# GpSimd node pass: order of the residual add, the statistics waits and the normalisation, with a shared [P, 1] go buffer

A Trainium2 kernel in raw Bass, reviewed for correctness before it was run.

## The reference

~~~python
import numpy as np
import jax
import jax.numpy as jnp
def _softmax(x, axis=-1):
    return jax.nn.softmax(x, axis=axis)
def _gelu(x):
    return jax.nn.gelu(x, approximate=True)
def _silu(x):
    return jax.nn.silu(x)
def _sigmoid(x):
    return jax.nn.sigmoid(x)
def _layernorm(x, axis=-1, eps=1e-05):
    m = jnp.mean(x, axis=axis, keepdims=True)
    v = jnp.var(x, axis=axis, keepdims=True)
    return (x - m) / jnp.sqrt(v + eps)
def _scatter_add(tgt, idx, src, axis=0):
    return tgt.at[idx].add(src)
def _segment_sum(src, seg, n):
    return jax.ops.segment_sum(src, seg, n)
kernel_name = 'mk_gnn_preln_d2_gnn_r64_d02b62'
def setup_inputs(seed: int=0):
    np.random.seed(seed)
    _w = jnp.asarray
    def _rec_inputs():
        import jax
        import jax.numpy as jnp
        _gk = jax.random.key(seed)
        x = -0.000202 + 1 * jax.random.normal(jax.random.fold_in(_gk, 1), (50000, 128), jnp.float32)
        src = jax.random.randint(jax.random.fold_in(_gk, 2), (25000,), 0, 50000, jnp.int32)
        dst = jnp.minimum((50000 * jax.random.uniform(jax.random.fold_in(_gk, 3), (25000,)) ** 2.0).astype(jnp.int32), 49999)
        _o = jnp.argsort(dst, stable=True)
        src = src[_o]
        dst = dst[_o]
        edge_attr_128 = -5.16925e-05 + 1.00005 * jax.random.normal(jax.random.fold_in(_gk, 11), (25000, 128), jnp.float32)
        return (x, src, dst, edge_attr_128)
    x, src, dst, edge_attr_128 = _rec_inputs()
    def _L0_gnn_setup():
        import jax, jax.numpy as jnp
        import numpy as np
        N, E, F = (50000, 12500, 128)
        DELTA = 1.0
        EPS = 1e-05
        def _pna_forward(x, edge_index, W_pre, b_pre, W_post, b_post, W_lin, b_lin):
            src, dst = (edge_index[0], edge_index[1])
            n = x.shape[0]
            h = jnp.concatenate([x[dst], x[src]], axis=-1)
            m = h @ W_pre.T + b_pre
            deg = jax.ops.segment_sum(jnp.ones((m.shape[0],), m.dtype), dst, num_segments=n)
            deg_c = jnp.maximum(deg, 1.0)[:, None]
            has_edge = (deg > 0)[:, None]
            mx = jax.ops.segment_max(m, dst, num_segments=n)
            mx = jnp.where(has_edge, mx, 0.0)
            mn = jax.ops.segment_min(m, dst, num_segments=n)
            mn = jnp.where(has_edge, mn, 0.0)
            s1 = jax.ops.segment_sum(m, dst, num_segments=n)
            s2 = jax.ops.segment_sum(m * m, dst, num_segments=n)
            mean = s1 / deg_c
            var = s2 / deg_c - mean * mean
            std = jnp.sqrt(jax.nn.relu(var) + EPS)
            agg = jnp.concatenate([mx, mn, mean, std], axis=-1)
            log_deg = jnp.log(deg_c + 1.0)
            amp = log_deg / DELTA
            att = DELTA / log_deg
            scaled = jnp.concatenate([agg, agg * amp, agg * att], axis=-1)
            out = jnp.concatenate([x, scaled], axis=-1) @ W_post.T + b_post
            return out @ W_lin.T + b_lin
        key = jax.random.key(seed)
        ks = jax.random.split(key, 6)
        x = jax.random.normal(ks[0], (N, F), dtype=jnp.float32)
        edge_index = jax.random.randint(ks[1], (2, E), 0, N, dtype=jnp.int32)
        W_pre = jax.random.normal(ks[2], (F, 2 * F), dtype=jnp.float32) * (2 * F) ** (-0.5)
        b_pre = jnp.zeros((F,), jnp.float32)
        W_post = jax.random.normal(ks[3], (F, 13 * F), dtype=jnp.float32) * (13 * F) ** (-0.5)
        b_post = jnp.zeros((F,), jnp.float32)
        W_lin = jax.random.normal(ks[4], (F, F), dtype=jnp.float32) * F ** (-0.5)
        b_lin = jnp.zeros((F,), jnp.float32)
        return {'x': x, 'edge_index': edge_index, 'W_pre': W_pre, 'b_pre': b_pre, 'W_post': W_post, 'b_post': b_post, 'W_lin': W_lin, 'b_lin': b_lin}
    _L0_gnn_all = _L0_gnn_setup()
    _L0_gnn_in = {k: v for k, v in _L0_gnn_all.items() if k in ('W_pre', 'b_pre', 'W_post', 'b_post', 'W_lin', 'b_lin')}
    del _L0_gnn_all
    def _L1_gnn_setup():
        import jax, jax.numpy as jnp
        import numpy as np
        N_NODES = 50000
        N_EDGES = 12500
        F_X = 128
        F_E = 128
        HID = 256
        F_OUT = 128
        key = jax.random.key(seed)
        k1, k2, k3, k4, k5 = jax.random.split(key, 5)
        x = jax.random.normal(k1, (N_NODES, F_X), dtype=jnp.float32)
        edge_index = jax.random.randint(k2, (2, N_EDGES), 0, N_NODES, dtype=jnp.int64)
        edge_attr = jax.random.normal(k3, (N_EDGES, F_E), dtype=jnp.float32)
        din = F_X + F_E
        W1 = jax.random.normal(k4, (din, HID), dtype=jnp.float32) * (1.0 / np.sqrt(din))
        b1 = jnp.zeros((HID,), dtype=jnp.float32)
        W2 = jax.random.normal(k5, (HID, F_OUT), dtype=jnp.float32) * (1.0 / np.sqrt(HID))
        b2 = jnp.zeros((F_OUT,), dtype=jnp.float32)
        return {'x': x, 'edge_index': edge_index, 'edge_attr': edge_attr, 'W1': W1, 'b1': b1, 'W2': W2, 'b2': b2}
    _L1_gnn_all = _L1_gnn_setup()
    _L1_gnn_in = {k: v for k, v in _L1_gnn_all.items() if k in ('W1', 'b1', 'W2', 'b2')}
    del _L1_gnn_all
    return {'x': x, 'src': src, 'dst': dst, 'edge_attr_128': edge_attr_128, 'L0_gnn_W_pre': _L0_gnn_in['W_pre'], 'L0_gnn_b_pre': _L0_gnn_in['b_pre'], 'L0_gnn_W_post': _L0_gnn_in['W_post'], 'L0_gnn_b_post': _L0_gnn_in['b_post'], 'L0_gnn_W_lin': _L0_gnn_in['W_lin'], 'L0_gnn_b_lin': _L0_gnn_in['b_lin'], 'L1_gnn_W1': _L1_gnn_in['W1'], 'L1_gnn_b1': _L1_gnn_in['b1'], 'L1_gnn_W2': _L1_gnn_in['W2'], 'L1_gnn_b2': _L1_gnn_in['b2']}
def reference(x, src, dst, edge_attr_128, L0_gnn_W_pre, L0_gnn_b_pre, L0_gnn_W_post, L0_gnn_b_post, L0_gnn_W_lin, L0_gnn_b_lin, L1_gnn_W1, L1_gnn_b1, L1_gnn_W2, L1_gnn_b2):
    import jax
    import jax.numpy as jnp
    def _L0_gnn_ref(x, edge_index, W_pre, b_pre, W_post, b_post, W_lin, b_lin):
        import jax, jax.numpy as jnp
        import numpy as np
        N, E, F = (50000, 12500, 128)
        DELTA = 1.0
        EPS = 1e-05
        def _pna_forward(x, edge_index, W_pre, b_pre, W_post, b_post, W_lin, b_lin):
            src, dst = (edge_index[0], edge_index[1])
            n = x.shape[0]
            h = jnp.concatenate([x[dst], x[src]], axis=-1)
            m = h @ W_pre.T + b_pre
            deg = jax.ops.segment_sum(jnp.ones((m.shape[0],), m.dtype), dst, num_segments=n)
            deg_c = jnp.maximum(deg, 1.0)[:, None]
            has_edge = (deg > 0)[:, None]
            mx = jax.ops.segment_max(m, dst, num_segments=n)
            mx = jnp.where(has_edge, mx, 0.0)
            mn = jax.ops.segment_min(m, dst, num_segments=n)
            mn = jnp.where(has_edge, mn, 0.0)
            s1 = jax.ops.segment_sum(m, dst, num_segments=n)
            s2 = jax.ops.segment_sum(m * m, dst, num_segments=n)
            mean = s1 / deg_c
            var = s2 / deg_c - mean * mean
            std = jnp.sqrt(jax.nn.relu(var) + EPS)
            agg = jnp.concatenate([mx, mn, mean, std], axis=-1)
            log_deg = jnp.log(deg_c + 1.0)
            amp = log_deg / DELTA
            att = DELTA / log_deg
            scaled = jnp.concatenate([agg, agg * amp, agg * att], axis=-1)
            out = jnp.concatenate([x, scaled], axis=-1) @ W_post.T + b_post
            return out @ W_lin.T + b_lin
        return _pna_forward(x, edge_index, W_pre, b_pre, W_post, b_post, W_lin, b_lin)
    def _L1_gnn_ref(x, edge_index, edge_attr, W1, b1, W2, b2):
        import jax, jax.numpy as jnp
        import numpy as np
        N_NODES = 50000
        N_EDGES = 12500
        F_X = 128
        F_E = 128
        HID = 256
        F_OUT = 128
        num_nodes = x.shape[0]
        dst = edge_index[1]
        sums = jax.ops.segment_sum(edge_attr, dst, num_segments=num_nodes)
        ones = jnp.ones((edge_attr.shape[0],), dtype=edge_attr.dtype)
        counts = jax.ops.segment_sum(ones, dst, num_segments=num_nodes)
        agg = sums / jnp.maximum(counts, 1.0)[:, None]
        node_inputs = jnp.concatenate([x, agg], axis=-1)
        h = jax.nn.relu(node_inputs @ W1 + b1)
        return h @ W2 + b2
    edge_index = jnp.stack([src, dst])
    h = jnp.maximum(_layernorm(x, axis=-1), 0.0)
    x = x + _L0_gnn_ref(h, edge_index, L0_gnn_W_pre, L0_gnn_b_pre, L0_gnn_W_post, L0_gnn_b_post, L0_gnn_W_lin, L0_gnn_b_lin)
    h = jnp.maximum(_layernorm(x, axis=-1), 0.0)
    x = x + _L1_gnn_ref(h, edge_index, edge_attr_128, L1_gnn_W1, L1_gnn_b1, L1_gnn_W2, L1_gnn_b2)
    return x
_drawn_inputs = setup_inputs
def setup_inputs(seed=0):
    import zlib
    import numpy as np
    out = dict(_drawn_inputs(seed))
    spreads = {'L0_gnn_b_pre': (0.0, 0.1),
     'L0_gnn_b_post': (0.0, 0.1),
     'L0_gnn_b_lin': (0.0, 0.1),
     'L1_gnn_b1': (0.0, 0.1),
     'L1_gnn_b2': (0.0, 0.1)}
    factors = {}
    for name, (base, spread) in spreads.items():
        noise = np.random.default_rng([zlib.crc32(name.encode()), seed]).standard_normal(out[name].shape)
        drawn = base * np.exp(spread * noise) if base else spread * noise
        out[name] = jnp.asarray(drawn.astype(out[name].dtype))
    for name, factor in factors.items():
        out[name] = (out[name] * factor).astype(out[name].dtype)
    return out
~~~

## The kernel before

This version passed the check below.

Parts that the change does not touch are left out, as marked.

~~~python
import math
import concourse.bass as bass
from concourse import mybir
ALU = mybir.AluOpType
ACT = mybir.ActivationFunctionType
F32 = mybir.dt.float32
BF16 = mybir.dt.bfloat16
F32R = mybir.dt.float32r
I32 = mybir.dt.int32
P = 128
TILES = 4
CHUNK = P * TILES
LN_EPS = 1e-5
STD_EPS = 1e-5
FAR = 1 << 20
RESET = -3.0e38
AGGS = 4
SCALERS = 3
MX, MN, ME, SD = range(AGGS)
def build(nc, x, src, dst, edge_attr, w_pre, b_pre, w_post, b_post, w_lin, b_lin, w1, b1, w2, b2, out):
    N, F = x.shape
    E = src.shape[0]
    HID = w1.shape[1]
    assert F == P and HID == 2 * P and N >= CHUNK and N < FAR
    NODE_CHUNKS = -(-N // CHUNK)
    EDGE_CHUNKS = -(-E // CHUNK)
    ROWS = 2 * EDGE_CHUNKS
    RW = 2 * P
    FULL_ROWS = E // RW
    REST = E - FULL_ROWS * RW
    assert ROWS <= P and 5 * ROWS <= CHUNK and FULL_ROWS == ROWS - 1 and REST > 0
    LAST_EDGE_ROWS = E - (EDGE_CHUNKS - 1) * CHUNK
    keep_row = nc.dram_tensor("keep_row", [ROWS * RW], BF16, kind="Internal").ap()
    reset_row = nc.dram_tensor("reset_row", [ROWS * RW], BF16, kind="Internal").ap()
    lift_row = nc.dram_tensor("lift_row", [ROWS * RW], BF16, kind="Internal").ap()
    inv_row = nc.dram_tensor("inv_row", [ROWS * RW], F32, kind="Internal").ap()
    def sb(name, shape, dt=F32):
        return nc.alloc_sbuf_tensor(name, shape, dt)
    bank = [nc.alloc_psum_tensor(f"bank{i}", [P, CHUNK], F32) for i in range(8)]
# ... lines 40 to 42 left out
    def sem(name):
        if name not in sems:
            sems[name] = nc.alloc_semaphore(name)
# ... lines 46 to 61 left out
    w1_hi = sb("w1_hi", [P, 2, HID], F32R)
    w1_lo = sb("w1_lo", [P, 2, HID], F32R)
    w2_sb = sb("w2_sb", [P, 2, P])
    w1_attr = sb("w1_attr", [P, HID])
    b1_col = sb("b1_col", [P, 2])
    b_pre_col = sb("b_pre_col", [P, 1])
    b_post_col = sb("b_post_col", [P, 1])
    b_post_wide = sb("b_post_wide", [P, P])
    b_lin_all = sb("b_lin_all", [P, P])
    b2_all = sb("b2_all", [P, TILES, P])
    edge_const = sb("edge_const", [P, TILES, P])
    lone_const = sb("lone_const", [P, TILES, P])
    lone_std = sb("lone_std", [P, SCALERS, P])
    eps_col = sb("eps_col", [P, 1])
    PAIR, LOW = 64, 32
    ones = sb("ones", [PAIR, P], F32R)
    b2_hi = sb("b2_hi", [PAIR, CHUNK], F32R)
    b2_rows = sb("b2_rows", [PAIR, CHUNK], F32R)
    hd = sb("hd", [P, 2, TILES, P])
    hd_flat = hd[:].rearrange("p b j f -> p (b j f)")
    dst_i = hd_flat[:, 0:RW + 2].bitcast(I32)
    dst_f = hd_flat[:, RW + 2:2 * RW + 4]
    src_i = hd_flat[:, 2 * RW + 4:3 * RW + 4].bitcast(I32)
    runs = sb("runs", [P, 5, 2, CHUNK])
    work = runs[:, 0:4].rearrange("p q b (n w) -> p (q b n) w", w=RW)
    pos_i = work[:, 15, :].bitcast(I32)
    first = work[:, 0, :]
    final = work[:, 1, :]
    pos1 = work[:, 2, :]
    start_mark = work[:, 3, :]
    start_scan = work[:, 4, :]
    seg_start = work[:, 5, :]
    row_max = sb("row_max", [1, P])
    row_carry = sb("row_carry", [1, P])
    carry_col = sb("carry_col", [P, 1])
    count = work[:, 6, :]
    inv_count = sb("inv_count", [P, RW])
    keep_sb = sb("keep_sb", [P, RW], BF16)
    reset_sb = sb("reset_sb", [P, RW], BF16)
    lift_sb = sb("lift_sb", [P, RW], BF16)
    far_sb = work[:, 7, :]
    far_diff = work[:, 8, :]
    far_pick = work[:, 9, :]
    to_turn = work[:, 10:15, :]
    index = sb("index", [P, 3, ROWS, 2], I32)
    scale = sb("scale", [P, 2, ROWS, 2])
    nx1 = sb("nx1", [P, 2, TILES, P])
    nx1b = runs[:, 0:2].rearrange("p q b (j f) -> p (q b) j f", f=P)
    nh2 = sb("nh2", [P, 2, TILES, P])
    nh2t = sb("nh2t", [P, 2, CHUNK], F32R)
    nut = sb("nut", [P, 2, 2, CHUNK])
    nh2l = sb("nh2l", [P, 2, CHUNK], F32R)
    nout = sb("nout", [P, 2, TILES, P])
    nbn1 = sb("nbn1", [P, 2, TILES, 6])
    nmv1 = sb("nmv1", [P, 4, TILES, 2])
    nsd1 = sb("nsd1", [P, 2, TILES])
    nrs1 = sb("nrs1", [P, 4, TILES])
    nms1 = sb("nms1", [P, 4, 1])
    nbn2 = sb("nbn2", [P, 2, TILES, 6])
    nmv2 = sb("nmv2", [P, 2, TILES, 2])
    nsd2 = sb("nsd2", [P, 2, TILES])
    nrs2 = sb("nrs2", [P, 2, TILES])
    nms2 = sb("nms2", [P, 2, TILES])
    xs = sb("xs", [P, 4, TILES, P])
    nx = xs
    xd = sb("xd", [P, 4, TILES, P])
    w_post_sb = xd[:].rearrange("p s j f -> p (s j f)")[:, 0:13 * P]
    xdc = sb("xdc", [P, 2, TILES, P])
    nxc = xdc
    keep = sb("keep", [P, 4, CHUNK], BF16)
    reset = sb("reset", [P, 4, CHUNK], BF16)
    lift = sb("lift", [P, 4, CHUNK], BF16)
    inv = sb("inv", [P, 4, CHUNK])
    idx = sb("idx", [P, 4, 2, TILES], I32)
    stats_go = sb("stats_go", [P, 1])
    gather_go = sb("gather_go", [P, 1])
    oidx = sb("oidx", [P, 4, TILES], I32)
    amp_att = sb("amp_att", [P, 4, 2, TILES])
    bn1 = sb("bn1", [P, 2, 2 * TILES, 6])
    mv1 = sb("mv1", [P, 2, 2 * TILES, 2])
    sd1 = sb("sd1", [P, 2, 2 * TILES])
    rs1 = sb("rs1", [P, 2, 2 * TILES])
    ms1 = sb("ms1", [P, 2, 2 * TILES])
    hs = sb("hs", [P, 2, TILES, P])
    nh = hs
    hst = sb("hst", [P, 2, CHUNK])
    nht = hst
    hdt = sb("hdt", [P, 2, CHUNK], F32R)
    hdl = sb("hdl", [P, 2, CHUNK], F32R)
    bsq = sb("bsq", [P, 2, CHUNK])
    run_max, run_min, run_sum, run_sq, run_attr = (runs[:, q] for q in range(5))
    w1_sb = run_attr.rearrange("p b (k h) -> p (b k) h", h=HID)[:, 0:2, :]
    mean_b = sb("mean_b", [P, CHUNK])
    mean_b2 = sb("mean_b2", [P, CHUNK])
    var = sb("var", [P, CHUNK])
    whole = sb("whole", [P, 2, CHUNK])
    agg_hi = sb("agg_hi", [P, 2, AGGS - 1, CHUNK], F32R)
    agg_lo = sb("agg_lo", [P, 2, AGGS - 1, CHUNK], F32R)
    agg_sd = sb("agg_sd", [P, 2, CHUNK])
    attr_mean = sb("attr_mean", [P, 2, CHUNK])
    part = sb("part", [P, 2, P])
    part2 = sb("part2", [P, 2, P])
    x1 = nx1
    bn2 = sb("bn2", [P, 2, TILES, 6])
    mv2 = sb("mv2", [P, 2, TILES, 2])
    sd2 = sb("sd2", [P, 2, TILES])
    rs2 = sb("rs2", [P, 2, TILES])
    ms2 = sb("ms2", [P, 2, TILES])
    h2 = nh2
    h2t = nh2t
    h2l = nh2l
    ut = nut
    eout = nout
    NU, EU = 4, 4
    N_LO, N_HI, N_LOOP = -6, NODE_CHUNKS + 3, 6
    N_LOOPS = (NODE_CHUNKS - 7 - N_LOOP) // NU
    E_LO, E_HI, E_LOOP = -4, EDGE_CHUNKS + 2, 4
    E_LOOPS = (EDGE_CHUNKS - 5 - E_LOOP) // EU
    TURNS = 4
    def run_passes(eng, node_step, edge_step, first_step=N_LO):
        for k in range(first_step, N_LOOP):
            node_step(k, 0)
        with eng.Fori(0, N_LOOPS) as i:
            for u in range(NU):
                node_step(N_LOOP + u, i)
        for k in range(N_LOOP + N_LOOPS * NU, N_HI):
            node_step(k, 0)
            if E_LO <= k - N_HI + 1 < 0:
                edge_step(k - N_HI + 1, 0)
        for k in range(0, E_LOOP):
            edge_step(k, 0)
        with eng.Fori(0, E_LOOPS) as i:
            for u in range(EU):
                edge_step(E_LOOP + u, i)
        for k in range(E_LOOP + E_LOOPS * EU, E_HI):
            edge_step(k, 0)
    def node(c):
        return 0 <= c < NODE_CHUNKS
    def edge(c):
        return 0 <= c < EDGE_CHUNKS
    def node_rows(ap, c, i):
        base = min(c * CHUNK, N - CHUNK) + i * (NU * CHUNK)
        return ap[bass.ds(base, CHUNK), :].rearrange("(p j) f -> p j f", j=TILES)
    with nc.Block() as block:
        @block.sync
        def _(sp):
            sp.wait_ge(sem("pad_written"), 1)
            e = sem("edge_list_in")
            d = dst.tensor
            sp.dma_start(dst_i[0:1, 1:RW + 2], bass.AP(tensor=d, offset=0, ap=[[RW + 1, 1], [1, RW + 1]])).then_inc(e, 16)
            sp.dma_start(dst_i[1:FULL_ROWS, :],
# ... lines 213 to 231 left out
            r = sem("rows_out")
            def node_step(k, i):
                if k == 0:
                    sp.wait_ge(sem("masks_done"), 1)
                    sp.dma_start(keep_row.rearrange("(r w) -> r w", w=RW), keep_sb[0:ROWS, :]).then_inc(r, 16)
                    sp.dma_start(reset_row.rearrange("(r w) -> r w", w=RW), reset_sb[0:ROWS, :]).then_inc(r, 16)
                    sp.dma_start(lift_row.rearrange("(r w) -> r w", w=RW), lift_sb[0:ROWS, :]).then_inc(r, 16)
                    sp.dma_start(inv_row.rearrange("(r w) -> r w", w=RW), inv_count[0:ROWS, :]).then_inc(r, 16)
                c = k + 6
                if node(c):
                    if c >= 4:
                        sp.wait_ge(sem("n_norm1"), c - 3 + NU * i)
                        sp.wait_ge(sem("n_norm1_act"), c - 3 + NU * i)
                        sp.wait_ge(sem("n_norm1_pool"), c - 3 + NU * i)
                        sp.wait_ge(sem("n_xc"), c - 3 + NU * i)
                    sp.dma_start(nx[:, c % 4], node_rows(x, c, i)).then_inc(sem(f"n_in{c % 4}"), 16)
                c = k - 3
                if node(c):
                    sp.wait_ge(sem("n_out"), c + 1 + NU * i)
                    if c == NODE_CHUNKS - 1:
                        sp.wait_ge(sem(f"n_stored{(c - 1) % 2}"), 16 * ((c - 1) // 2 + 1))
                    sp.dma_start(node_rows(out, c, i), nout[:, c % 2]).then_inc(sem(f"n_stored{c % 2}"), 16)
            def edge_step(k, i):
                c = k + 4
                if edge(c):
                    s = c % 4
                    if c == 0:
                        sp.wait_ge(r, 64)
                    if c >= 4:
                        sp.wait_ge(sem("e_attr_mean"), c - 3 + EU * i)
                    m = sem(f"e_masks_in{s}")
                    for dst_sb, row in ((keep, keep_row), (reset, reset_row), (lift, lift_row), (inv, inv_row)):
                        sp.dma_start(dst_sb[:, s, :],
                                     row[bass.ds(c * CHUNK + i * (EU * CHUNK), CHUNK)]
                                     .rearrange("(a w) -> a w", a=1).to_broadcast([P, CHUNK])).then_inc(m, 16)
                c = k + 2
                if edge(c):
                    s = c % 2
                    if c >= 2:
                        sp.wait_ge(sem("e_turned_attr"), c - 1 + EU * i)
                    a = sem(f"e_attr_in{s}")
                    if c < EDGE_CHUNKS - 1:
                        rows = edge_attr[bass.ds(c * CHUNK + i * (EU * CHUNK), CHUNK), :]
                        sp.dma_start(attr[:, s], rows.rearrange("(j p) f -> p j f", p=P)).then_inc(a, 16)
                    else:
                        full = LAST_EDGE_ROWS // P
                        base = c * CHUNK
                        sp.dma_start(attr[:, s, 0:full, :],
                                     edge_attr[base:base + full * P, :].rearrange("(j p) f -> p j f", p=P)).then_inc(a, 16)
                        sp.dma_start(attr[0:LAST_EDGE_ROWS - full * P, s, full, :],
                                     edge_attr[base + full * P:E, :]).then_inc(a, 16)
            run_passes(sp, node_step, edge_step)
        @block.gpsimd
        def _(pool):
            fixed = sem("ident_ready")
            pool.memset(ident[:], 0.0).then_inc(sem("ident_zero"), 1)
            pool.iota(pos_i, pattern=[[1, RW]], base=1, channel_multiplier=RW).then_inc(sem("pos_ready"), 1)
            pool.wait_ge(sem("ident_zero"), 1)
            pool.affine_select(out=ident[:], in_=ident[:], compare_op=ALU.not_equal, fill=1.0, base=0,
                               pattern=[[-1, P]], channel_multiplier=1).then_inc(sem("ident_ready"), 1)
            pool.wait_ge(sem("const_ready"), 2)
            def node_step(k, i):
                c = k
                if node(c):
                    pool.wait_ge(sem("n_x1"), c + 1 + NU * i)
                    if c >= 4:
                        pool.wait_ge(sem("n_out"), c - 3 + NU * i)
                    if c == 0:
                        pool.wait_ge(sem("weights_in"), 16 * 13)
                    pool.tensor_tensor(nx1b[:, c % 4], nx1[:, c % 2], b2_all[:], ALU.add).then_inc(sem("n_x1b"), 1)
                c = k + 2
                if node(c):
                    pool.wait_ge(sem(f"n_in{c % 4}"), 16 * (c // 4 + 1) + 16 * i)
                    if c >= 2:
                        pool.wait_ge(sem("n_x1"), c - 1 + NU * i)
                    pool.wait_ge(sem("n_rs1"), c + 1 + NU * i)
                    if c >= 2:
                        pool.wait_ge(sem("n_turn1"), c - 1 + NU * i)
                    pool.tensor_tensor(nxc[:, c % 2], nx[:, c % 4], lone_const[:], ALU.add).then_inc(sem("n_xc"), 1)
                    for j in (2, 3):
                        last = pool.tensor_scalar(nh[:, c % 2, j, :], nx[:, c % 4, j, :], nmv1[:, c % 4, j, 0:1],
                                                  nrs1[:, c % 4, j:j + 1], ALU.subtract, ALU.mult)
                    last.then_inc(sem("n_norm1_pool"), 1)
            def low_part(a, c, i):
                pool.wait_ge(sem(f"e_hi{a}"), c + 1 + EU * i)
                if c >= 2:
                    pool.wait_ge(sem("e_layer0"), TILES * (c - 1) + TILES * EU * i)
                pool.tensor_tensor(agg_lo[:, c % 2, a, :], whole[:, a, :], agg_hi[:, c % 2, a, :],
                                   ALU.subtract).then_inc(sem(f"e_lo{a}"), 1)
            def edge_step(k, i):
                c = k + 1
                if edge(c):
                    pool.wait_ge(sem(f"e_gathered{c % 4}"), 16 * 2 * TILES * (c // 4 + 1) + 16 * 2 * TILES * i)
                    if c == 0:
                        pool.wait_ge(sem("n_x1"), NODE_CHUNKS)
                    if c >= 2:
                        pool.wait_ge(sem("e_mixed"), TILES * (c - 1) + TILES * EU * i)
                    pool.tensor_tensor(xdc[:, c % 2], xd[:, c % 4], edge_const[:], ALU.add).then_inc(sem("e_xdc"), 1)
                    t = bass.ds(2 * c + (2 * EU) * i, 2)
                    pool.tensor_copy(amp_att[:, c % 4].rearrange("p w (r h) -> p w r h", h=2), scale[:, :, t, :]).then_inc(sem("e_scale"), 1)
                if k == -1:
                    low_part(MX, 0, i)
                    low_part(MN, 0, i)
                c = k - 2
                if edge(c):
                    pool.wait_ge(fixed, 1)
                    pool.wait_ge(sem("e_out"), c + 1 + EU * i)
                    if c == 0:
                        for n in range(2):
                            pool.wait_ge(sem(f"n_stored{n}"), 16 * ((NODE_CHUNKS - n + 1) // 2))
                    if c >= 4:
                        pool.wait_ge(sem(f"e_scattered{c % 4}"), 16 * TILES * (c // 4) + 16 * TILES * i)
                    t = bass.ds(2 * c + (2 * EU) * i, 2)
                    pool.tensor_copy(oidx[:, c % 4].rearrange("p (r h) -> p r h", h=2), index[:, 2, t, :]).then_inc(sem("e_oidx"), 1)
                c = k + 4
                if edge(c):
                    s = c % 4
                    pool.wait_ge(fixed, 1)
                    if c == 0:
                        pool.wait_ge(sem("turned_out"), TURNS)
                        pool.wait_ge(sem("n_norm1"), NODE_CHUNKS)
                        pool.wait_ge(sem("n_norm1_act"), NODE_CHUNKS)
                        pool.wait_ge(sem("n_xc"), NODE_CHUNKS)
                    if c >= 4:
                        pool.wait_ge(sem(f"e_gathered{s}"), 16 * 2 * TILES * (c // 4) + 16 * 2 * TILES * i)
                        pool.wait_ge(sem("e_norm1"), c - 3 + EU * i)
                        pool.wait_ge(sem("e_norm1d"), c - 3 + EU * i)
                        pool.wait_ge(sem("e_xdc"), c - 3 + EU * i)
                    t = bass.ds(2 * c + (2 * EU) * i, 2)
                    pool.tensor_copy(idx[:, s].rearrange("p w (r h) -> p w r h", h=2), index[:, 0:2, t, :]).then_inc(sem("e_idx"), 1)
                    pool.wait_ge(sem("e_idx"), c + 1 + EU * i)
                    if edge(k - 2):
                        pool.wait_ge(sem("e_oidx"), k - 1 + EU * i)
                    pool.tensor_tensor(gather_go[:], eps_col[:], eps_col[:], ALU.add)
                    g = sem(f"e_gathered{s}")
                    for j in range(TILES):
                        for which, rows in ((0, xs), (1, xd)):
                            pool.indirect_dma_start(
                                out=rows[:, s, j, :], out_offset=None, in_=x,
                                in_offset=bass.IndirectOffsetOnAxis(ap=idx[:, s, which, j:j + 1], axis=0)).then_inc(g, 16)
                c = k + 1
                if edge(c) and k >= 0:
                    low_part(MX, c, i)
                    low_part(MN, c, i)
                c = k - 2
                if edge(c):
                    if not edge(k + 4):
                        pool.wait_ge(sem("e_oidx"), k - 1)
                    for j in range(TILES):
                        pool.indirect_dma_start(
                            out=out, out_offset=bass.IndirectOffsetOnAxis(ap=oidx[:, c % 4, j:j + 1], axis=0),
                            in_=eout[:, c % 2, j, :], in_offset=None,
                            bounds_check=N - 1, oob_is_err=False).then_inc(sem(f"e_scattered{c % 4}"), 16)
                c = k
                if edge(c):
                    pool.wait_ge(sem("e_attr_run"), c + 1 + EU * i)
                    if c >= 2:
                        pool.wait_ge(sem("e_u_psum"), 2 * (c - 1) + 2 * EU * i)
                    if c < 4:
                        pool.wait_ge(sem(f"e_masks_in{c % 4}"), 64)
                    pool.tensor_tensor(attr_mean[:, c % 2, :], run_attr[:, c % 2, :], inv[:, c % 4, :],
                                       ALU.mult).then_inc(sem("e_attr_mean"), 1)
            run_passes(pool, node_step, edge_step)
            for s in range(4):
                pool.wait_ge(sem(f"e_scattered{s}"), 16 * TILES * ((EDGE_CHUNKS - s + 3) // 4))
        @block.tensor
        def _(pe):
            pe.wait_ge(sem("ident_ready"), 1)
            pe.wait_ge(sem("weights_in"), 16 * 13)
            pe.transpose(bank[0][:, 0:P], w_lin_sb[:], ident[:])
            pe.transpose(bank[0][:, P:2 * P], w_pre_sb[:, 0:P], ident[:])
            pe.transpose(bank[0][:, 2 * P:3 * P], w_pre_sb[:, P:2 * P], ident[:]).then_inc(sem("weights_turned"), 1)
            pe.wait_ge(sem("start_scanned"), 1)
            pe.transpose(bank[7][0:1, 0:ROWS], start_scan[0:ROWS, RW - 1:RW], ident[0:ROWS, 0:ROWS]).then_inc(sem("row_max_psum"), 1)
            pe.wait_ge(sem("row_carry_ready"), 1)
            pe.transpose(bank[6][0:ROWS, 0:1], row_carry[0:1, 0:ROWS], ident[0:1, 0:1]).then_inc(sem("carry_psum"), 1)
            pe.wait_ge(sem("weights_copied"), 1)
            for b in range(13):
                mm = pe.matmul(bank[1 + b // 4][:, b % 4 * P:(b % 4 + 1) * P], w_post_sb[:, b * P:(b + 1) * P], w_lin_t[:],
                               start=True, stop=True)
            mm.then_inc(sem("comb_ready"), 1)
            pe.wait_ge(sem("b_post_ready"), 1)
            pe.matmul(bank[5][:, 0:P], b_post_wide[:], w_lin_t[:], start=True, stop=True).then_inc(sem("const_psum"), 1)
            for n in range(5):
                pe.wait_ge(sem("to_turn_ready"), n + 1)
                for h, to in ((0, bank[0]), (1, bank[7])):
                    mm = pe.transpose(to[:, n * ROWS:(n + 1) * ROWS], to_turn[0:ROWS, n, h * P:(h + 1) * P],
                                      ident[0:ROWS, 0:ROWS])
            mm.then_inc(sem("turned"), 1)
            pe.wait_ge(sem("comb_copied"), 1)
            pe.wait_ge(sem("lone_std_ready"), 1)
            pe.wait_ge(sem("count_ready"), 1)
            for s in range(SCALERS):
                mm = pe.matmul(bank[6][:, 0:P], lone_std[:, s, :], comb_sd[:, s, :], start=(s == 0), stop=(s == SCALERS - 1))
            mm.then_inc(sem("const_psum"), 1)
            pe.wait_ge(sem("turned_out"), TURNS)
            def node_step(k, i):
                c = k + 1
                if node(c):
                    pe.wait_ge(sem("n_norm1"), c + 1 + NU * i)
                    pe.wait_ge(sem("n_norm1_act"), c + 1 + NU * i)
                    pe.wait_ge(sem("n_norm1_pool"), c + 1 + NU * i)
                    if c >= 1:
                        pe.wait_ge(sem("n_ht"), c + NU * i)
                    for j in range(TILES):
                        mm = pe.transpose(bank[0][:, j * P:(j + 1) * P], nh[:, c % 2, j, :], ident[:])
                    mm.then_inc(sem("n_turn1"), 1)
                c = k - 1
                if node(c):
# ... lines 441 to 593 left out
        def _(act):
# ... lines 595 to 603 left out
            def node_step(k, i):
                c = k
                if node(c):
                    act.wait_ge(sem("n_mv2"), c + 1 + NU * i)
                    if c >= 2:
                        act.wait_ge(sem("n_rs2"), c - 1 + NU * i)
                    act.activation(nsd2[:, c % 2, :], nmv2[:, c % 2, :, 1], ACT.Sqrt, bias=eps_col[:]).then_inc(sem("n_sd2"), 1)
                c = k + 1
                if node(c):
# ... lines 613 to 623 left out
                if node(c):
                    act.wait_ge(sem("n_mv1"), c + 1 + NU * i)
                    if c >= 2:
                        act.wait_ge(sem("n_rs1"), c - 1 + NU * i)
                    act.activation(nsd1[:, c % 2, :], nmv1[:, c % 4, :, 1], ACT.Sqrt, bias=eps_col[:]).then_inc(sem("n_sd1"), 1)
                c = k
                if node(c):
# ... lines 631 to 639 left out
                if node(c):
                    act.wait_ge(sem("n_ms1"), c + 1 + NU * i)
                    if c >= 2:
                        act.wait_ge(sem("n_turn1"), c - 1 + NU * i)
                    act.activation(nh[:, c % 2, 1, :], nx[:, c % 4, 1, :], ACT.Identity,
                                   scale=nrs1[:, c % 4, 1:2], bias=nms1[:, c % 4, :]).then_inc(sem("n_norm1_act"), 1)
                c = k - 2
# ... lines 647 to 652 left out
            def edge_step(k, i):
                c = k - 1
                if edge(c):
                    act.wait_ge(sem("e_mv2"), c + 1 + EU * i)
                    if c >= 2:
                        act.wait_ge(sem("e_rs2"), c - 1 + EU * i)
                    act.activation(sd2[:, c % 2, :], mv2[:, c % 2, :, 1], ACT.Sqrt, bias=eps_col[:]).then_inc(sem("e_sd2"), 1)
                c = k + 1
                if edge(c):
# ... lines 662 to 682 left out
                if edge(c):
                    act.wait_ge(sem("e_mv1"), c + 1 + EU * i)
                    if c >= 2:
                        act.wait_ge(sem("e_rs1"), c - 1 + EU * i)
                    act.activation(sd1[:, c % 2, :], mv1[:, c % 2, :, 1], ACT.Sqrt, bias=eps_col[:]).then_inc(sem("e_sd1"), 1)
                c = k + 1
                if edge(c):
# ... lines 690 to 740 left out
                if edge(c):
# ... lines 742 to 745 left out
                    act.wait_ge(sem("e_var_pos"), c + 1 + EU * i)
                    act.activation(agg_sd[:, c % 2, :], var[:], ACT.Sqrt, bias=eps_col[:]).then_inc(sem("e_std"), 1)
            run_passes(act, node_step, edge_step)
        @block.vector
        def _(dve):
# ... lines 751 to 757 left out
            dve.memset(src_i, 0).then_inc(sem("pad_written"), 1)
            dve.memset(eps_col[:], LN_EPS).then_inc(sem("eps_ready"), 1)
            log2 = math.log(2.0)
            for s, v in enumerate((1.0, log2, 1.0 / log2)):
                last = dve.memset(lone_std[:, s, :], math.sqrt(STD_EPS) * v)
            last.then_inc(sem("lone_std_ready"), 1)
            R = slice(0, ROWS)
# ... lines 765 to 771 left out
            after(dve.tensor_tensor(final[R], dst_f[R, 1:RW + 1], dst_f[R, 2:RW + 2], ALU.not_equal))
            dve.tensor_scalar(keep_sb[R], first[R], -1.0, 1.0, ALU.mult, ALU.add)
            dve.tensor_scalar(reset_sb[R], first[R], RESET, None, ALU.mult)
            dve.tensor_scalar(lift_sb[R], first[R], -RESET, None, ALU.mult)
            after(dve.tensor_tensor(start_mark[R], first[R], pos1[R], ALU.mult))
            dve.tensor_tensor_scan(start_scan[R], start_mark[R], start_mark[R], 0.0, ALU.max, ALU.max).then_inc(sem("start_scanned"), 1)
            after(dve.tensor_scalar(far_sb[R], pos1[R], float(FAR), None, ALU.add))
            after(dve.tensor_tensor(far_diff[R], dst_f[R, 1:RW + 1], far_sb[R], ALU.subtract))
            after(dve.tensor_tensor(far_pick[R], far_diff[R], final[R], ALU.mult))
            dve.tensor_tensor(to_turn[R, 2, :], far_pick[R], far_sb[R], ALU.add).then_inc(sem("to_turn_ready"), 1)
            dve.memset(row_carry[:], 0.0)
            dve.wait_ge(sem("weights_turned"), 1)
# ... lines 784 to 794 left out
            after(dve.tensor_scalar(seg_start[R], start_scan[R], carry_col[R], None, ALU.max))
            dve.scalar_tensor_tensor(count[R], pos1[R], 1.0, seg_start[R], ALU.add, ALU.subtract).then_inc(sem("count_ready"), 1)
            dve.wait_ge(sem("count_ready"), 1)
            dve.reciprocal(inv_count[R], count[R]).then_inc(sem("masks_done"), 1)
            dve.wait_ge(sem("amp_ready"), 1)
            dve.reciprocal(to_turn[R, 4, :], to_turn[R, 3, :]).then_inc(sem("to_turn_ready"), 2)
            def node_step(k, i):
# ... lines 802 to 805 left out
                if node(k + 3):
                    c, b, s = k + 3, (k + 3) % 2, (k + 3) % 4
                    dve.wait_ge(sem(f"n_in{s}"), 16 * (c // 4 + 1) + 16 * i)
                    for j in range(TILES):
                        last = dve.bn_stats(nbn1[:, b, j, :], nx[:, s, j, :])
                    last.then_inc(sem("n_bn1"), 1)
                    dve.wait_ge(sem("n_bn1"), c + 1 + NU * i)
# ... lines 813 to 825 left out
                if node(k + 2):
# ... lines 827 to 830 left out
                    if c >= 2:
                        dve.wait_ge(sem("n_turn1"), c - 1 + NU * i)
                    dve.tensor_scalar(nh[:, c % 2, 0, :], nx[:, c % 4, 0, :], nmv1[:, c % 4, 0, 0:1], nrs1[:, c % 4, 0:1],
                                      ALU.subtract, ALU.mult).then_inc(sem("n_norm1"), 1)
                if node(k):
# ... lines 836 to 846 left out
                if node(k - 3):
# ... lines 848 to 852 left out
                    dve.tensor_tensor(nout[:, b], bank[5][:].rearrange("p (j f) -> p j f", j=TILES), nx1b[:, c % 4],
                                      ALU.add).then_inc(sem("n_out"), 1)
                if node(k + 1):
                    c, b = k + 1, (k + 1) % 2
                    dve.wait_ge(sem("n_y_psum"), c + 1 + NU * i)
                    dve.wait_ge(sem("n_xc"), c + 1 + NU * i)
                    if c >= 2:
                        dve.wait_ge(sem("n_x1b"), c - 1 + NU * i)
                        dve.wait_ge(sem("n_norm2"), c - 1 + NU * i)
                    dve.tensor_tensor(nx1[:, b], bank[1][:].rearrange("p (j f) -> p j f", j=TILES), nxc[:, b],
                                      ALU.add).then_inc(sem("n_x1"), 1)
                    dve.wait_ge(sem("n_x1"), c + 1 + NU * i)
                    for j in range(TILES):
# ... lines 866 to 879 left out
            dve.wait_ge(sem("lone_std_ready"), 1)
            dve.tensor_scalar(ones[:], lone_std[0:PAIR, 0, :], 0.0, 1.0, ALU.mult, ALU.add)
            b2_wide = b2_all[:].rearrange("p j f -> p (j f)")
            dve.tensor_copy(b2_hi[:], b2_wide[0:PAIR])
# ... lines 884 to 887 left out
            for j in range(TILES):
                last = dve.tensor_tensor(edge_const[:, j, :], bank[5][:, 0:P], b_lin_all[:], ALU.add)
            last.then_inc(sem("const_ready"), 1)
            dve.wait_ge(sem("const_ready"), 1)
            dve.wait_ge(sem("const_psum"), 2)
            for j in range(TILES):
                last = dve.tensor_tensor(lone_const[:, j, :], bank[6][:, 0:P], edge_const[:, j, :], ALU.add)
            last.then_inc(sem("const_ready"), 1)
            node_step(-2, 0)
# ... lines 897 to 908 left out
            def mix_amp(c, j, i):
# ... lines 910 to 914 left out
                dve.scalar_tensor_tensor(part[:, j % 2, :], acc[:, P:2 * P], amp_att[:, c % 4, 0, j:j + 1],
                                         xdc[:, c % 2, j, :], ALU.mult, ALU.add).then_inc(sem("e_part"), 1)
            def mix_att(c, j, i):
                acc = bank[5 + j % 2]
                dve.wait_ge(sem("e_part"), TILES * c + j + 1 + TILES * EU * i)
                dve.scalar_tensor_tensor(part2[:, j % 2, :], acc[:, 2 * P:3 * P], amp_att[:, c % 4, 1, j:j + 1],
                                         part[:, j % 2, :], ALU.mult, ALU.add).then_inc(sem("e_part2"), 1)
            def mix_plain(c, j, i):
                acc = bank[5 + j % 2]
                dve.wait_ge(sem("e_part2"), TILES * c + j + 1 + TILES * EU * i)
                if j == 0 and c >= 2:
                    dve.wait_ge(sem("e_norm2"), c - 1 + EU * i)
                dve.tensor_tensor(x1[:, c % 2, j, :], acc[:, 0:P], part2[:, j % 2, :], ALU.add).then_inc(sem("e_mixed"), 1)
            def low_part(a, rows, c, i):
                dve.wait_ge(sem(f"e_hi{a}"), c + 1 + EU * i)
                dve.tensor_tensor(agg_lo[:, c % 2, a, :], rows, agg_hi[:, c % 2, a, :],
                                  ALU.subtract).then_inc(sem(f"e_lo{a}"), 1)
            def edge_step(k, i):
                have, ahead, behind = edge(k), edge(k + 1), edge(k - 1)
                if edge(k - 2):
# ... lines 935 to 941 left out
                    dve.tensor_tensor(eout[:, b], bank[7][:].rearrange("p (j f) -> p j f", j=TILES), x1[:, c % 2],
                                      ALU.add).then_inc(sem("e_out"), 1)
                if behind:
                    c, b = k - 1, (k - 1) % 2
# ... lines 946 to 976 left out
                if have:
# ... lines 978 to 985 left out
                    dve.tensor_tensor_scan(run_attr[:, b, :], keep[:, s, :], bank[2][:], before,
                                           ALU.mult, ALU.add).then_inc(sem("e_attr_run"), 1)
                    mix_amp(c, 0, i)
                if edge(k + 2):
# ... lines 990 to 1004 left out
                if ahead:
# ... lines 1006 to 1009 left out
                    dve.tensor_tensor_scan(run_max[:, b, :], reset[:, s, :], bank[3][:],
                                           run_max[:, 1 - b, end] if c else 0.0, ALU.add, ALU.max).then_inc(sem("e_max"), 1)
                    dve.tensor_tensor_scan(run_min[:, b, :], lift[:, s, :], bank[3][:],
                                           run_min[:, 1 - b, end] if c else 0.0, ALU.add, ALU.min).then_inc(sem("e_min"), 1)
                    dve.tensor_tensor_scan(run_sum[:, b, :], keep[:, s, :], bank[3][:],
                                           run_sum[:, 1 - b, end] if c else 0.0, ALU.mult, ALU.add).then_inc(sem("e_sum"), 1)
                if behind:
                    p = k - 1
# ... lines 1018 to 1022 left out
                if ahead:
                    dve.tensor_tensor_scan(run_sq[:, b, :], keep[:, s, :], bsq[:, b, :],
                                           run_sq[:, 1 - b, end] if c else 0.0, ALU.mult, ALU.add).then_inc(sem("e_sqsum"), 1)
                    dve.wait_ge(sem("e_sum"), c + 1 + EU * i)
                    if c >= 1:
# ... lines 1028 to 1031 left out
                if ahead:
# ... lines 1033 to 1036 left out
                    dve.scalar_tensor_tensor(whole[:, MX, :], bank[4][:], b_pre_col[:], run_max[:, b, :],
                                             ALU.add, ALU.add).then_inc(sem(f"e_whole{MX}"), 1)
                if have:
                    mix_att(k, 1, i)
                if ahead:
# ... lines 1042 to 1044 left out
                    dve.scalar_tensor_tensor(whole[:, MN, :], bank[4][:], b_pre_col[:], run_min[:, b, :],
                                             ALU.add, ALU.add).then_inc(sem(f"e_whole{MN}"), 1)
                if have:
                    mix_plain(k, 1, i)
                if ahead:
# ... lines 1050 to 1054 left out
                    dve.scalar_tensor_tensor(mean_b[:], bank[4][:], b_pre_col[:], mean_b[:],
                                             ALU.add, ALU.add).then_inc(sem(f"e_whole{ME}"), 1)
                    dve.wait_ge(sem("e_sq_mean"), c + 1 + EU * i)
                    dve.tensor_tensor(var[:], var[:], mean_b2[:], ALU.subtract).then_inc(sem("e_var"), 1)
# ... lines 1059 to 1085 left out
_NAMES = ["x", "src", "dst", "edge_attr_128", "L0_gnn_W_pre", "L0_gnn_b_pre", "L0_gnn_W_post", "L0_gnn_b_post",
          "L0_gnn_W_lin", "L0_gnn_b_lin", "L1_gnn_W1", "L1_gnn_b1", "L1_gnn_W2", "L1_gnn_b2"]
def kernel(**inputs):
# ... lines 1089 to 1093 left out
    for name in _NAMES:
        a = np.ascontiguousarray(inputs[name])
        arrays[f"in_{name}"] = a
        args.append(nc.dram_tensor(f"in_{name}", a.shape, mybir.dt.from_np(a.dtype), kind="ExternalInput").ap())
    y = nc.dram_tensor("y", arrays["in_x"].shape, mybir.dt.float32, kind="ExternalOutput").ap()
# ... lines 1099 to 1102 left out
~~~

## The change

The GpSimd part of the node pass adds `lone_const` to a loaded chunk and normalises two of its four row groups. The add needs only the loaded chunk and a free `nxc` slot, so it is issued before the waits on `n_rs1` and `n_turn1`, and GpSimd does useful work while the statistics are still being computed. A small [P, 1] add now carries those later waits in front of the two `tensor_scalar` instructions. Its output buffer is shared with the similar add before the edge gathers, hence the new name `pool_go`.

~~~diff
--- before.py
+++ after.py
@@ -133,9 +133,9 @@
     lift = sb("lift", [P, 4, CHUNK], BF16)
     inv = sb("inv", [P, 4, CHUNK])
     idx = sb("idx", [P, 4, 2, TILES], I32)
     stats_go = sb("stats_go", [P, 1])
-    gather_go = sb("gather_go", [P, 1])
+    pool_go = sb("pool_go", [P, 1])
     oidx = sb("oidx", [P, 4, TILES], I32)
     amp_att = sb("amp_att", [P, 4, 2, TILES])
     bn1 = sb("bn1", [P, 2, 2 * TILES, 6])
     mv1 = sb("mv1", [P, 2, 2 * TILES, 2])
@@ -303,12 +303,13 @@
                 if node(c):
                     pool.wait_ge(sem(f"n_in{c % 4}"), 16 * (c // 4 + 1) + 16 * i)
                     if c >= 2:
                         pool.wait_ge(sem("n_x1"), c - 1 + NU * i)
+                    pool.tensor_tensor(nxc[:, c % 2], nx[:, c % 4], lone_const[:], ALU.add).then_inc(sem("n_xc"), 1)
                     pool.wait_ge(sem("n_rs1"), c + 1 + NU * i)
                     if c >= 2:
                         pool.wait_ge(sem("n_turn1"), c - 1 + NU * i)
-                    pool.tensor_tensor(nxc[:, c % 2], nx[:, c % 4], lone_const[:], ALU.add).then_inc(sem("n_xc"), 1)
+                    pool.tensor_tensor(pool_go[:], eps_col[:], eps_col[:], ALU.add)
                     for j in (2, 3):
                         last = pool.tensor_scalar(nh[:, c % 2, j, :], nx[:, c % 4, j, :], nmv1[:, c % 4, j, 0:1],
                                                   nrs1[:, c % 4, j:j + 1], ALU.subtract, ALU.mult)
                     last.then_inc(sem("n_norm1_pool"), 1)
@@ -361,9 +362,9 @@
                     pool.tensor_copy(idx[:, s].rearrange("p w (r h) -> p w r h", h=2), index[:, 0:2, t, :]).then_inc(sem("e_idx"), 1)
                     pool.wait_ge(sem("e_idx"), c + 1 + EU * i)
                     if edge(k - 2):
                         pool.wait_ge(sem("e_oidx"), k - 1 + EU * i)
-                    pool.tensor_tensor(gather_go[:], eps_col[:], eps_col[:], ALU.add)
+                    pool.tensor_tensor(pool_go[:], eps_col[:], eps_col[:], ALU.add)
                     g = sem(f"e_gathered{s}")
                     for j in range(TILES):
                         for which, rows in ((0, xs), (1, xd)):
                             pool.indirect_dma_start(
~~~

## The check

The check is the build for the chip, then a run in the instruction-level simulator with its race detector on. The run must end, and the outputs must be finite and agree with the reference within bounds. The ways it can end:

A. it passes
B. a data race: two accesses to the same memory (SBUF, PSUM or DRAM) that nothing orders, a PSUM bank conflict among them
C. a semaphore race: a wait that different increments can meet, or an increment or clear that is not ordered with a wait and can change what the wait sees
D. deadlock or hang: instructions wait on each other for ever, whether the build finds the cycle, the simulator stops, or the run times out
E. NaN or inf turns up in an output or on the way
F. wrong values: finite, but they differ from the reference by more than the check allows
G. a read of memory that was never written or still holds another tile's data, or an access out of bounds
H. the build refuses the kernel: no space, an operand or instruction that the hardware rules do not allow, or a check of the builder such as low-precision accumulation
I. the chip stops the program with an error

## The review, before the run

**Moved add: inputs.** `nxc[:, c % 2] = nx[:, c % 4] + lone_const` still follows `pool.wait_ge(sem(f"n_in{c % 4}"), ...)`. `lone_const` is covered by `pool.wait_ge(sem("const_ready"), 2)` before the pass. The add reads neither `nrs1` nor `nmv1`, so it does not need `n_rs1`. Safe.

**Moved add: output slot.** The visible reader of `nxc[:, c % 2]` is the DVE add into `nx1`. The wait `n_x1 >= c - 1` stays in front of the write, so the read for chunk c-2 has finished. `n_turn1` guards `nh`, not `nxc`, and still precedes the `tensor_scalar` pair that writes `nh`. The alias `xdc` is used only in the edge pass. Safe.

**Earlier `n_xc`.** It still rises once per chunk, 98 in all (ceil(50000/512)).
- DVE waits `n_xc >= c + 1` together with `n_y_psum` and does not use `n_xc` as a stand-in for the statistics.
- SP reloads slot c % 4 only after `n_norm1`, `n_norm1_act`, `n_norm1_pool` and `n_xc`. An early `n_xc` cannot release `nx` while the GpSimd `tensor_scalar` still reads it.

**Handover to the gathers.** Edge chunk 0 waits `n_norm1`, `n_norm1_act` and `n_xc`, but not `n_norm1_pool`.
- `edge_step(-4)` runs after `node_step(96)`, where GpSimd has waited `n_x1 >= 97`. That covers chunk 96 through PE's transpose, which itself waits `n_norm1_pool`. Chunk 96 used slot 0, the slot gathered first.
- Slot 1 held chunk 97. It is gathered after `node_step(97)`, which waits `n_x1 >= 98`.

`n_xc` was already raised before the `tensor_scalar` pair, so this order was not lost.

**Deadlock.** No wait is added or raised. The add moves ahead of two waits in one in-order stream, so DVE can only be released sooner. The `NU * i` terms are unchanged. Safe.

**`eps_col` read during the node pass.** DVE writes it once, before the increments of `const_ready` that GpSimd waits for. There is a second path: the ACT Sqrt uses `eps_col` as bias and feeds `n_sd1`, then `n_rs1`, which GpSimd waits for just before the new add. The ACT prologue is not shown. Ordered.

**Pointer scalars.** `nmv1` and `nrs1` for chunk c are ready at `n_rs1 >= c + 1`. The go add takes the place between wait and `tensor_scalar` that the residual add had, so both scalars are read after the wait and one engine instruction later.

**Least trusted: `pool_go`.** Every node trip writes it with no increment, and nothing reads it. Between the writes for chunks c and c+1, GpSimd waits `n_x1 >= c`, `n_rs1 >= c + 2` and `n_turn1 >= c`.
- The last of these proves the normalisation of chunk c-1, not of chunk c. No semaphore chain therefore proves that the earlier go write completed.
- In the edge pass the old `gather_go` did have such a proof, because `e_idx >= c + 1` belongs to a copy issued after the previous go write.
- What remains is one engine writing the same bytes twice in program order. The Trainium skill's GPSIMD Engine Reference says each core keeps its own 16 partitions and starts its next share after finishing the last. Its stated hazard is a read of partitions that another core wrote, which does not occur here.
- A detector demanding a semaphore even for same-engine write after write would object. One that honours in-order writes would not.

**Last node go write against first edge go write.** The `e_idx` wait on a later GpSimd copy separates them. Safe.

**Build and numerics.** The buffer keeps its [P, 1] shape, and the instruction form already built for the gathers. No arithmetic on results changes. No `gather_go` remains in the shown code, and all GpSimd code is shown.

Chances: A 0.79, B 0.14, C 0.01, D 0.02, E 0.01, F 0.01, G 0.01, H 0.01, I 0.00.

Forecast: A.

## The result

The version failed with a data race.

~~~text
RaceCondition: Single-core race (core 0)
WRITE(pool_go) without proper synchronization with prior op WRITE(pool_go) which is Pool instruction #10, but this WRITE is only synchronized with Pool instructions through #8.
Prior Instruction I-424 :  PL TensorTensor wait:S[n_rs1]>=1 out=[dt.float32@pool_go_set:[[1, 128], [1, 1]]] in=[dt.float32@eps_col_set:[[1, 128], [1, 1]], dt.float32@eps_col_set:[[1, 128], [1, 1]]] op=AluOpType.add 
Current Instruction I-430 :  PL TensorTensor wait:S[n_rs1]>=2 out=[dt.float32@pool_go_set:[[1, 128], [1, 1]]] in=[dt.float32@eps_col_set:[[1, 128], [1, 1]], dt.float32@eps_col_set:[[1, 128], [1, 1]]] op=AluOpType.add 
~~~

## The repair

A later version passed the same check. Against the failing version:

~~~diff
--- before.py
+++ after.py
@@ -128,19 +128,20 @@
     w_post_sb = xd[:].rearrange("p s j f -> p (s j f)")[:, 0:13 * P]
     xdc = sb("xdc", [P, 2, TILES, P])
     nxc = xdc
     keep = sb("keep", [P, 4, CHUNK], BF16)
     reset = sb("reset", [P, 4, CHUNK], BF16)
     lift = sb("lift", [P, 4, CHUNK], BF16)
     inv = sb("inv", [P, 4, CHUNK])
     idx = sb("idx", [P, 4, 2, TILES], I32)
     stats_go = sb("stats_go", [P, 1])
-    pool_go = sb("pool_go", [P, 1])
+    norm_go = sb("norm_go", [P, 2])
+    gather_go = sb("gather_go", [P, 1])
     oidx = sb("oidx", [P, 4, TILES], I32)
     amp_att = sb("amp_att", [P, 4, 2, TILES])
     bn1 = sb("bn1", [P, 2, 2 * TILES, 6])
     mv1 = sb("mv1", [P, 2, 2 * TILES, 2])
     sd1 = sb("sd1", [P, 2, 2 * TILES])
     rs1 = sb("rs1", [P, 2, 2 * TILES])
     ms1 = sb("ms1", [P, 2, 2 * TILES])
     hs = sb("hs", [P, 2, TILES, P])
     nh = hs
@@ -302,19 +303,19 @@
                 c = k + 2
                 if node(c):
                     pool.wait_ge(sem(f"n_in{c % 4}"), 16 * (c // 4 + 1) + 16 * i)
                     if c >= 2:
                         pool.wait_ge(sem("n_x1"), c - 1 + NU * i)
                     pool.tensor_tensor(nxc[:, c % 2], nx[:, c % 4], lone_const[:], ALU.add).then_inc(sem("n_xc"), 1)
                     pool.wait_ge(sem("n_rs1"), c + 1 + NU * i)
                     if c >= 2:
                         pool.wait_ge(sem("n_turn1"), c - 1 + NU * i)
-                    pool.tensor_tensor(pool_go[:], eps_col[:], eps_col[:], ALU.add)
+                    pool.tensor_tensor(norm_go[:, c % 2:c % 2 + 1], eps_col[:], eps_col[:], ALU.add)
                     for j in (2, 3):
                         last = pool.tensor_scalar(nh[:, c % 2, j, :], nx[:, c % 4, j, :], nmv1[:, c % 4, j, 0:1],
                                                   nrs1[:, c % 4, j:j + 1], ALU.subtract, ALU.mult)
                     last.then_inc(sem("n_norm1_pool"), 1)
             def low_part(a, c, i):
                 pool.wait_ge(sem(f"e_hi{a}"), c + 1 + EU * i)
                 if c >= 2:
                     pool.wait_ge(sem("e_layer0"), TILES * (c - 1) + TILES * EU * i)
                 pool.tensor_tensor(agg_lo[:, c % 2, a, :], whole[:, a, :], agg_hi[:, c % 2, a, :],
@@ -357,19 +358,19 @@
                         pool.wait_ge(sem(f"e_gathered{s}"), 16 * 2 * TILES * (c // 4) + 16 * 2 * TILES * i)
                         pool.wait_ge(sem("e_norm1"), c - 3 + EU * i)
                         pool.wait_ge(sem("e_norm1d"), c - 3 + EU * i)
                         pool.wait_ge(sem("e_xdc"), c - 3 + EU * i)
                     t = bass.ds(2 * c + (2 * EU) * i, 2)
                     pool.tensor_copy(idx[:, s].rearrange("p w (r h) -> p w r h", h=2), index[:, 0:2, t, :]).then_inc(sem("e_idx"), 1)
                     pool.wait_ge(sem("e_idx"), c + 1 + EU * i)
                     if edge(k - 2):
                         pool.wait_ge(sem("e_oidx"), k - 1 + EU * i)
-                    pool.tensor_tensor(pool_go[:], eps_col[:], eps_col[:], ALU.add)
+                    pool.tensor_tensor(gather_go[:], eps_col[:], eps_col[:], ALU.add)
                     g = sem(f"e_gathered{s}")
                     for j in range(TILES):
                         for which, rows in ((0, xs), (1, xd)):
                             pool.indirect_dma_start(
                                 out=rows[:, s, j, :], out_offset=None, in_=x,
                                 in_offset=bass.IndirectOffsetOnAxis(ap=idx[:, s, which, j:j + 1], axis=0)).then_inc(g, 16)
                 c = k + 1
                 if edge(c) and k >= 0:
                     low_part(MX, c, i)
~~~

## Why

**The lines.** The change puts a small add into every node trip: `pool.tensor_tensor(pool_go[:], eps_col[:], eps_col[:], ALU.add)`. It carries no `then_inc`, and every trip writes the same [P, 1] buffer. Two such writes are ordered for the race detector only if an explicit drain stands between them or the second one's waits reach a Pool increment issued at or after the first.

**The trips in the message.** The wait in front of the go add is `n_rs1 >= c + 1`. The prior instruction shows `wait:S[n_rs1]>=1`, which is chunk 0. The current one shows `wait:S[n_rs1]>=2`, which is chunk 1. They are the first two go writes.

**What chunk 1 has waited for.** The waits on `n_x1` and `n_turn1` stand under `if c >= 2`, so chunk 1 issues neither. It has `n_in1 >= 16` and `n_rs1 >= 2`. The first Pool increment issued behind chunk 0's go write is `last.then_inc(sem("n_norm1_pool"), 1)`. Nothing chunk 1 waits for depends on that increment or a later one. The tool says the same: the prior write is Pool instruction #10, and the new one is "only synchronized with Pool instructions through #8". Counted back from #10 in the shown code, #9 is chunk 0's `nxc` add and #8 is the `affine_select` on `ident`.

**Later trips.** The `n_turn1` wait does not close the gap. For chunk c+1 it is `n_turn1 >= c`, which means PE has turned chunks 0 to c-1. PE waits `n_norm1_pool` before each turn, so go writes through chunk c-1 are proved. By this wait the go write of chunk c is one short. The tool stopped at the first pair, and much of the PE and DVE code behind `n_x1` and `n_rs1` is left out, so whether a longer chain orders later pairs is not shown.

**The repair.** The buffer becomes `norm_go = sb("norm_go", [P, 2])` and the write goes to `norm_go[:, c % 2:c % 2 + 1]`. The earlier write to the same column now belongs to chunk c-2. Chunk c waits `n_turn1 >= c - 1`, so PE has turned chunk c-2. PE waited `n_norm1_pool >= c - 1` before that turn, and that increment was issued behind chunk c-2's go write. Chunks 0 and 1 use different columns and need no order. Two successive go writes to one column are now ordered by waits that were already there, and the order is real. It is not a suppression. No result depended on the unordered write, because nothing reads the buffer.

**Lines without a part in it.**
- The `nxc` add stays in its new place, ahead of the `n_rs1` and `n_turn1` waits, in the version that passed.
- The separate `gather_go` goes back to the old name. By the code, sharing was ordered: `e_idx >= c + 1` comes from a Pool copy issued after the last node go write and after each earlier gather go write. A two-column buffer shared with the gathers was not run.

**Not settled.** Whether the go add is needed at all between the waits and the `tensor_scalar` pair is not shown; a version without it was not run.

## On a chip

By the code, only the checker has cause to object: every write to `pool_go` stores the same value, `eps_col` plus `eps_col`, and no instruction reads it, so the order of two writes cannot change an output. This rests on the code. The skill's GPSIMD page adds that each core serves its own 16 partitions and takes up the next instruction after its share, and the hazard it states is a read of partitions another core wrote.

## The review in hindsight

The review named the cause and chose another letter. It put `pool_go` as the least trusted place and wrote "No semaphore chain therefore proves that the earlier go write completed". It then gave B 0.14.

The step that went wrong is the weighing after "What remains is one engine writing the same bytes twice in program order". The sentence is true, but the support given with it is about what the chip would do. The check includes the detector. The review named both kinds of detector and, without support, put most of its weight on one that honours program order on one engine.

The kernel hinted against that weighting. It waits on its own engine's semaphores, though in these two places a read of the written data is involved: `pool.wait_ge(sem("ident_zero"), 1)` between the memset and the `affine_select` on `ident`, and `dve.wait_ge(sem("count_ready"), 1)` before the reciprocal. Some of its scratch alternates by parity, as in `part[:, j % 2, :]`; some, such as `var`, does not. The review had also found that `gather_go`, which passed, had a proof of completion and `pool_go` had none. That difference was the one to weigh.

A smaller slip: the list of waits between two go writes includes `n_x1` and `n_turn1`, but `if c >= 2` removes both for chunk 1, the trip that failed. The formulas give `>= 0` there, so the conclusion that nothing proves the earlier write was not affected.

## What to carry to other kernels

When an engine other than TensorE writes scratch on every trip, find the wait or explicit drain that proves the previous write to those bytes complete, even if the same engine made it and nobody reads it. Here the race detector reported two writes by one engine that no semaphore chain linked. Count how many trips behind the existing waits reach: if they prove trip c-2 but not c-1, one slot is too few; with two slots, check the waits again for every writer and reader of each slot. Count the first trips apart, because guards such as `if c >= 2` drop waits there.
